# A change to a kernel

A Trainium2 kernel in raw Bass. Each change is traced through the code before it is run; then its result is given, and at the end why.

## The inputs

From the reference program:

~~~python
kernel_name = 'mk_conv_attn_hybrid_d2_conv_nchw1024_r4_29b6e8'
~~~

The reference program's inputs, by name, type and shape:

~~~text
x: float32 [16, 256, 14, 14]
L0_conv_w1: float32 [64, 256, 1, 1]
L0_conv_b1: float32 [64]
L0_conv_g1: float32 [64]
L0_conv_be1: float32 [64]
L0_conv_w2: float32 [64, 64, 3, 3]
L0_conv_b2: float32 [64]
L0_conv_g2: float32 [64]
L0_conv_be2: float32 [64]
L0_conv_w3: float32 [256, 64, 1, 1]
L0_conv_b3: float32 [256]
L0_conv_g3: float32 [256]
L0_conv_be3: float32 [256]
L0_conv_residual_scale: float32 [1]
L1_attn_w_qkv: float32 [256, 768]
L1_attn_w_out: float32 [256, 256]
L1_attn_b_out: float32 [256]
L1_ffn_gate_w: float32 [256, 8]
L1_ffn_gate_b: float32 [8]
L1_ffn_w1: float32 [8, 256, 1024]
L1_ffn_b1: float32 [8, 1024]
L1_ffn_w2: float32 [8, 1024, 256]
L1_ffn_b2: float32 [8, 256]
~~~

## The kernel

This version passes the check below. Parts that the changes do not touch are left out, as marked.

~~~python
from contextlib import ExitStack
import concourse.bass as bass
from concourse import mybir
F32 = mybir.dt.float32
I32 = mybir.dt.int32
FR = mybir.dt.float32r
U32 = mybir.dt.uint32
ALU = mybir.AluOpType
ACT = mybir.ActivationFunctionType
X = mybir.AxisListType.X
B, C, HW, SIDE = 16, 256, 196, 14
TOKENS = B * HW
MID = 64
HALF = HW // 2
TILES = B * 2
# ... lines 16 to 18 left out
E, FF = 8, 1024
BN_EPS = LN_EPS = 1e-5
COLS = -(-TOKENS // 128) + 1
NONE = E * COLS
ROW = C + E + 1
SLOTS = (2 * TOKENS - E) // 128 + E
W1HI, W1LO, W2HI, W2LO = 0, 2 * FF, 4 * FF, 6 * FF
WSET = 8 * FF
BSET = FF + C
UNITS = 2 * E
UW = 2 * FF
EARLY = 2
LAG = {"in": 0, "norm": 1, "qkv": 2, "soft": 3, "ctx": 4, "out": 5, "norm2": 6}
STEPS = {
    "in": {"vec": ["mix0", "mix1"], "act": ["relu0", "relu1", "keep"], "pe": ["turn"]},
    "norm": {"vec": ["stat0", "stat1", "agg0", "agg1"], "act": ["norm0", "norm1", "xT"], "pe": ["xT"], "pool": ["bias"]},
    "qkv": {"pe": ["v", "q", "k"]},
    "soft": {"vec": ["kneg", "qmax", "qsub", "qsum", "qrec", "krec"],
             "act": ["v", "kexp0", "kexp1", "qexp", "kT"], "pe": ["kT"], "pool": ["q"]},
    "ctx": {"vec": ["ctx0", "ctx1"], "act": ["proj"], "pe": ["ctx", "proj"]},
    "out": {"vec": ["add"], "pe": ["out"]},
    "norm2": {"vec": ["stat0", "stat1", "agg0", "agg1"], "act": ["norm0", "norm1", "xT"], "pe": ["xT", "logits"]},
    "root": {"vec": ["eps", "seed", "guess"] + [f"newton{k}{m}" for k in range(3) for m in range(3)] + ["shift"]},
    "route": {"vec": ["bias", "max", "sub", "sum", "top0", "top1", "top2", "top3", "at0", "at1", "at2", "at3",
                      "atf", "den", "den2", "ones", "denr", "both", "count", "comb", "run", "scale",
                      "pos", "prods", "sums", "slots"],
              "act": ["exp"], "pe": ["rank"]},
}
ROUTE_LAG = 8
# ... lines 48 to 53 stand in the diff
def moe_block(nc, x, w1t, w2t, w3t, norms, res_scale, wqkv, wout, bout, gate_w, gate_b, ew1, ew2, eb, out):
    split_w = nc.dram_tensor("split_weights", [E, 128, 2, 2 * UW], F32, kind="Internal").ap()
    norm_rows = nc.dram_tensor("rows_by_expert", [128 * (NONE + 1), ROW], F32, kind="Internal").ap()
    ctx = ExitStack()
    with ctx:
        def sb(name, shape, dt=F32):
            return ctx.enter_context(nc.sbuf_tensor(name, shape, dt))
        def sem(name):
            return ctx.enter_context(nc.semaphore(name))
        img = sb("img", [128, B, 4 * HW])
        vecs = sb("vecs", [128, 3, 3, 2])
        bst = sb("bst", [128, 2, CHUNKS, 6])
        bmv = sb("bmv", [128, 2, 2])
        bn = sb("bn", [128, 8, 2])
        rs = sb("rs", [128, 6])
        coef = sb("coef", [128, 3, 2, 2])
        wq = sb("wq", [128, 2, 3 * C])
        wo = sb("wo", [128, 2, C])
        bo2 = sb("bo2", [HALF, 2, C])
        gw = sb("gw", [128, 2, E])
        gb = sb("gb", [HALF, 4, E])
        ident = sb("ident", [128, 128])
        ones = sb("ones", [HALF, 128])
        upper = sb("upper", [HALF, HALF])
        heads = sb("heads", [128, 128])
        iotf = sb("iotf", [128, 64])
        expert_id = sb("expert_id", [HALF, 4, E])
        expert_row = sb("expert_row", [HALF, 4, E])
        tokid_i = sb("tokid_i", [HALF, TILES], I32)
        xT = sb("xT", [128, 2, 2, HW])
        stt = sb("stt", [HALF, 2, 2, 2, 6])
        mv = sb("mv", [HALF, 2, 2, 2, 2])
        sm = sb("sm", [HALF, 2, 4, 2, 2])
        qr = sb("qr", [HALF, 2, 3, 2 * HEADS])
        kx = sb("kx", [128, 2, 3, 2])
        lg = sb("lg", [HALF, 2, 4, E])
        rt = sb("rt", [HALF, 12, 4, E])
        rv = sb("rv", [HALF, 2, 8, 4])
        top = sb("top", [HALF, 4, 8])
        topi = sb("topi", [HALF, 4, 8], U32)
        topf = sb("topf", [HALF, 2, 4])
        run = sb("run", [HALF, 2, E])
# ... lines 96 to 103 stand in the diff
        tb = sb("tb", [128, 5, 64])
        tbi = sb("tbi", [128, 2, 64], I32)
        packed = sb("packed", [128, 2, SLOTS // 4])
        packedi = sb("packedi", [128, SLOTS // 4], I32)
        last_tile = sb("last_tile", [128, E], I32)
        is_expert = big[:, 1]
        wset = sb("wset", [128, 2 * WSET], FR)
        bset = sb("bset", [128, 2 * BSET])
        wsel = sb("wsel", [128, E])
        meta = sb("meta", [128, 2])
        raw = [wset[:, a * 3 * UW:a * 3 * UW + UW].bitcast(F32) for a in range(2)]
        part_hi = [wset[:, a * 3 * UW + UW:a * 3 * UW + 2 * UW] for a in range(2)]
        part_lo = [wset[:, a * 3 * UW + 2 * UW:(a + 1) * 3 * UW] for a in range(2)]
        with ExitStack() as scope:
            def mem(name, shape, dt=F32):
                return scope.enter_context(nc.sbuf_tensor(name, shape, dt))
            pad = mem("pad", [128, B * 256], FR)
            mid2 = mem("mid2", [128, TOKENS], FR)
            relu = mem("relu", [128, 2, CW])
            w1s = mem("w1s", [128, 2, 128])
            w2s = mem("w2s", [128, 9, MID])
            w2c = mem("w2c", [128, 9, 2, MID], FR)
            cr = mem("cr", [128, 2, CW])
            w3s = mem("w3s", [128, C])
            w3h = mem("w3h", [128, C], FR)
            w3l = mem("w3l", [128, C], FR)
        with ExitStack() as scope:
            def mem(name, shape):
                return scope.enter_context(nc.sbuf_tensor(name, shape, F32))
            rows = mem("rows", [HALF, RING, 2, ROW])
            tc = mem("tc", [128, 2, 2, HW])
            xh = mem("xh", [HALF, 2, 2, C])
            qe = mem("qe", [HALF, 2, 2 * C])
            qn = mem("qn", [HALF, 2, 2 * C])
            ek = mem("ek", [128, 2, 2, HW])
            vT = mem("vT", [128, 3, 2, HW])
            ekt = mem("ekt", [HALF, 2, 2, C])
            cT = mem("cT", [128, 2, 2, 128])
            pr = mem("pr", [128, 2, 2, C])
            xT2 = mem("xT2", [128, 2, 2, HW])
        xr = sb("xr", [128, XR, ROW])
        xrTh = sb("xrTh", [128, 2, C], FR)
        xrTl = sb("xrTl", [128, 2, C], FR)
        hb = sb("hb", [128, 2, FF])
        hTh = sb("hTh", [128, 2, FF], FR)
        hTl = sb("hTl", [128, 2, FF], FR)
        yb = sb("yb", [128, 2, C])
        ys = sb("ys", [128, YS, C])
        ps = ctx.enter_context(nc.psum_tensor("ps", [128, 8, 512], F32))
        psT, psX, psQ, psK, psV = (ps[:, n, :] for n in range(5))
        psE, psC, psL = ps[:, 5, :], ps[:, 6, :], ps[:, 7, :]
        s_x = [sem(f"x_loaded{q}") for q in range(4)]
        s_w1 = sem("conv1_weights_loaded")
        s_wc = sem("conv_weights_loaded")
        s_wa = sem("attention_weights_loaded")
        s_const = sem("constants_built")
        s_conv = sem("conv_products")
        s_cst = sem("conv_stats")
        s_fin = sem("conv_coefficients")
        s_ca = sem("conv_applied")
        s_wh = sem("conv_weights_leading")
        s_wl = sem("conv_weights_rest")
        s_ph = sem("conv_input_leading")
        s_pl = sem("conv_input_rest")
        s_cr = sem("conv_products_of_rest_kept")
        s_cs = sem("conv_products_summed")
        s_sp = sem("softplus_steps")
        S = {st: {en: sem(f"{st}_steps_of_{en}") for en in STEPS[st]} for st in STEPS}
        s_rows = [sem(f"rows_sent_to_experts{a}") for a in range(RING // 2)]
# ... lines 173 to 177 left out
        s_tab = sem("table_steps")
# ... lines 179 to 191 left out
        s_hb = sem("hidden_biased")
# ... lines 193 to 206 left out
        def pad_ends(eng, which):
            eng.wait_ge(s_tab, 1)
            for e in range(which * E // 2, (which + 1) * E // 2):
                at = eng.value_load(pad_at[0:1, e:e + 1], min_val=0, max_val=128 * (NONE - 1))
                eng.dma_start(norm_rows[bass.ds(at, 128), :], padrow[:, :]).then_inc(s_ends[which], 16)
        @block.sync
        def _(sp):
# ... lines 214 to 223 left out
            sp.dma_start(rs[:, 0:1], res_scale.rearrange("(a b) -> a b", a=1).to_broadcast([128, 1])).then_inc(s_wc, 16)
# ... lines 225 to 245 left out
            for j in range(2):
                sp.dma_start(bo2[:, j, :], bout.rearrange("(a n) -> a n", a=1).to_broadcast([HALF, C])).then_inc(s_wa, 16)
            for j in range(4):
                sp.dma_start(gb[:, j, :], gate_b.rearrange("(a n) -> a n", a=1).to_broadcast([HALF, E])).then_inc(s_wa, 16)
            def load_expert(e, end=None):
# ... lines 251 to 260 left out
                sp.dma_start(bset[:, p * BSET:(p + 1) * BSET],
                             eb[e:e + 1, :].to_broadcast([128, BSET])).then_inc(s_w, 16)
            sp.wait_ge(s_const, NCONST)
            sp.dma_start(norm_rows[128 * NONE:128 * (NONE + 1), :], padrow[:, :]).then_inc(s_padw, 16)
# ... lines 265 to 271 left out
            for n in range(SLOTS_A):
# ... lines 273 to 275 left out
                if 0 <= i < B:
                    wait_for(sp, "out", "vec", "add", i)
# ... lines 278 to 286 left out
            sp.wait_ge(s_tab, TAB_STEPS)
            ends = [sp.value_load(last_tile[0:1, e - 2:e - 1], min_val=1, max_val=SLOTS) for e in range(2, E)]
# ... lines 289 to 291 left out
        def _(pool):
# ... lines 293 to 298 left out
            for t, v in ((ident, 0.0), (ones, 1.0), (upper, 1.0), (heads, 1.0), (padrow, 0.0)):
                built(pool.memset(t[:, :], v))
            built(pool.memset(run[:, :, :], 0.0))
# ... lines 302 to 309 left out
            built(pool.affine_select(out=hv, in_=hv, compare_op=ALU.is_ge, fill=0.0,
                                     base=0, pattern=[[-DH, 8], [0, DH]], channel_multiplier=1))
            built(pool.affine_select(out=hv, in_=hv, compare_op=ALU.is_ge, fill=0.0,
                                     base=DH - 1, pattern=[[DH, 8], [0, DH]], channel_multiplier=-1))
            built(pool.affine_select(out=lt[:, :, :], in_=lt[:, :, :], compare_op=ALU.is_ge, fill=0.0,
                                     base=0, pattern=[[1, E], [-1, E]], channel_multiplier=0))
            built(pool.iota(padrow[:, C + E:ROW].bitcast(I32), pattern=[[0, 1]], base=TOKENS, channel_multiplier=1))
            built(pool.tensor_copy(iotf[:, :], iot))
            for j in range(4):
                built(pool.tensor_copy(expert_id[:, j, :], iot[0:HALF, 0:E]))
            for j in range(4):
                built(pool.tensor_scalar(expert_row[:, j, :], expert_id[:, j, :], float(128 * COLS), None, ALU.mult))
            assert count[0] == NCONST
            def split_rest(u):
                a = u % 2
                pool.wait_ge(s_hi, u + 1)
                pool.tensor_tensor(part_lo[a], raw[a], part_hi[a].bitcast(F32), ALU.subtract).then_inc(s_lo, 1)
            pool.wait_ge(s_wh, 2)
            pool.tensor_tensor(w2c[:, :, 1, :], w2s[:, :, :], w2c[:, :, 0, :].bitcast(F32),
                               ALU.subtract).then_inc(s_wl, 1)
            pool.tensor_tensor(w3l[:, :], w3s[:, :], w3h[:, :].bitcast(F32), ALU.subtract).then_inc(s_wl, 1)
# ... lines 331 to 333 left out
            def norm_bias(i):
                wait_for(pool, "norm", "act", "norm1", i)
                t = img[0:HALF, i, 0:2 * C]
                pool.tensor_tensor(t, t, bo2[:, :, :].rearrange("p j d -> p (j d)"), ALU.add).then_inc(S["norm"]["pool"], 1)
            def soft_q(i):
# ... lines 339 to 341 left out
                pool.tensor_tensor(qn[:, p, :].rearrange("p (g d) -> p g d", d=DH),
                                   qe[:, p, :].rearrange("p (g d) -> p g d", d=DH),
                                   qr[:, p, 2, :].unsqueeze(2).to_broadcast([HALF, 2 * HEADS, DH]),
                                   ALU.mult).then_inc(S["soft"]["pool"], 1)
            def send_rows(g, j):
                at = 2 * g % RING + j
                if j == 0:
                    wait_for(pool, "route", "vec", "scale", g)
                    wait_for(pool, "norm2", "act", "norm1", 2 * g + 1)
                    pool.tensor_copy(rows[:, at:at + 2, :, C + E:ROW].bitcast(I32).rearrange("p i j r -> p (i j r)"),
# ... lines 352 to 354 left out
                for h in range(2):
                    for k in range(2):
                        t = 2 * j + h
                        pool.indirect_dma_start(norm_rows, bass.IndirectOffsetOnAxis(slot[:, g % 2, k, t:t + 1], 0),
                                                rows[:, at, h, :], None).then_inc(s_rows[g % (RING // 2)], 16)
            pool.wait_ge(s_wa, 9 * 16)
            for n in range(SLOTS_A):
                if 0 <= n - LAG["norm"] < B:
                    norm_bias(n - LAG["norm"])
                if 0 <= n - LAG["soft"] < B:
# ... lines 365 to 367 left out
            send_rows(B // 2 - 1, 1)
            pool.wait_ge(s_res, 16 * B)
            pool.wait_ge(s_padw, 32)
            def add_rows(i, r):
# ... lines 372 to 375 left out
                pool.indirect_dma_start(out, bass.IndirectOffsetOnAxis(xr[:, r % XR, C + E:ROW].bitcast(U32), 0), ys[:, r % YS, :], None,
                                        compute_op=ALU.add).then_inc(s_add, 16)
# ... lines 378 to 382 left out
        def _(act):
# ... lines 384 to 441 left out
            def norm2_norm(i, n):
                if i >= RING:
                    g = (i - RING) // 2
                    act.wait_ge(s_rows[g % (RING // 2)], 128 * (g // (RING // 2) + 1))
                normalise("norm2", 1, i, n, [rows[:, i % RING, j, 0:C] for j in range(2)])
# ... lines 447 to 450 left out
            def soft_v(i):
                wait_for(act, "qkv", "pe", "v", i)
                wait_for(act, "out", "pe", "out", i - 3)
                act.copy(vT[:, i % 3, :, :].rearrange("p k n -> p (k n)"), psV[:, 0:CW]).then_inc(S["soft"]["act"], 1)
            def soft_exps(i):
# ... lines 456 to 462 left out
                act.activation(qe[:, p, :], qe[:, p, :], ACT.Exp, scale=float(DH) ** -0.5).then_inc(S["soft"]["act"], 1)
# ... lines 464 to 466 left out
                wait_for(act, "ctx", "pe", "ctx", i - 2)
                act.copy(ekt[:, p, :, :].rearrange("p j d -> p (j d)"), psE[0:HALF, :]).then_inc(S["soft"]["act"], 1)
            def ctx_proj(i):
                wait_for(act, "ctx", "pe", "proj", i)
                wait_for(act, "out", "pe", "out", i - 2)
                act.copy(pr[:, i % 2, :, :].rearrange("p k d -> p (k d)"), psE[:, :]).then_inc(S["ctx"]["act"], 1)
            def norm2_xT(i):
                wait_for(act, "norm2", "pe", "xT", i)
                wait_for(act, "norm2", "pe", "logits", i - 2)
                act.copy(xT2[:, i % 2, :, :].rearrange("p k n -> p (k n)"), psL[:, 0:CW]).then_inc(S["norm2"]["act"], 1)
            def route_exp(g):
                wait_for(act, "route", "vec", "sub", g)
                act.activation(rt[:, 0], rt[:, 0], ACT.Exp).then_inc(S["route"]["act"], 1)
            for n in range(SLOTS_A):
                for stage, do in (("soft", soft_v), ("soft", soft_exps), ("in", in_relu),
                                  ("soft", soft_kT), ("norm2", lambda i: norm2_norm(i, n)),
                                  ("norm", lambda i: norm_norm(i, n)), ("in", in_keep), ("ctx", ctx_proj)):
                    if 0 <= n - LAG[stage] < B:
                        do(n - LAG[stage])
                if n >= ROUTE_LAG and n % 2 == 0 and (n - ROUTE_LAG) // 2 < B // 2:
                    route_exp((n - ROUTE_LAG) // 2)
                if n + EARLY < UNITS:
                    split_leading(n + EARLY)
                for stage, do in (("norm", norm_xT), ("norm2", norm2_xT)):
                    if 0 <= n - LAG[stage] < B:
# ... lines 492 to 499 stand in the diff
                act.wait_ge(s_ends[a], 16 * E // 2)
# ... lines 501 to 506 stand in the diff
                              ).then_inc(s_xr[r % XR], 16)
            def turned(i, p):
                act.wait_ge(s_eT, i + 1)
                act.copy(xrTh[:, p, :], ps[:, 0, 0:C]).then_inc(s_xhi, 1)
            def gelu(i, p):
                for h in range(2):
                    act.wait_ge(s_hb, 2 * i + h + 1)
                    act.activation(hb[:, p, h * 512:(h + 1) * 512], hb[:, p, h * 512:(h + 1) * 512],
                                   ACT.Gelu).then_inc(s_ge, 1)
            def turned_hidden(i, p):
                for h in range(2):
                    act.wait_ge(s_hT, 2 * i + h + 1)
                    act.copy(hTh[:, p, h * 512:(h + 1) * 512], ps[:, 3 + h, :]).then_inc(s_hhi, 1)
            def act_slot(m, r):
                st = isinstance(m, int)
                p = r % 2
                if not st or 0 <= m - 2 < SLOTS:
                    turned_hidden(m - 2, p)
                if not st or m < SLOTS:
                    turned(m, p)
                if not st or 0 <= m - 1 < SLOTS:
                    gelu(m - 1, 1 - p)
                if not st or m + 3 < SLOTS:
                    load_rows(m + 3, r + 3)
            for i in range(3):
# ... lines 532 to 535 left out
        def _(pe):
# ... lines 537 to 544 left out
            pv = pad[:, :].rearrange("p (b r c) -> p b r c", b=B, c=16)
# ... lines 546 to 613 left out
            def ctx_ctx(i):
# ... lines 615 to 617 left out
                wait_for(pe, "out", "vec", "add", i - 1)
# ... lines 619 to 623 left out
            def ctx_proj(i):
                p = i % 2
                wait_for(pe, "ctx", "vec", "ctx1", i)
                wait_for(pe, "soft", "act", "kT", min(i + 1, B - 1))
# ... lines 628 to 637 left out
            def norm2_xT(i):
# ... lines 639 to 642 left out
                for k in range(2):
                    for j in range(2):
                        last = pe.transpose(psL[:, k * HW + j * HALF:k * HW + (j + 1) * HALF],
                                            rows[:, i % RING, j, k * 128:(k + 1) * 128], ident[0:HALF, 0:HALF])
                last.then_inc(S["norm2"]["pe"], 1)
            def norm2_logits(i):
                wait_for(pe, "norm2", "act", "xT", i)
                wait_for(pe, "route", "vec", "bias", i // 2 - 1)
                for j in range(2):
                    at = CW + ((i % 2) * 2 + j) * E
                    for k in range(2):
                        last = pe.matmul(psL[0:HALF, at:at + E], xT2[:, i % 2, k, j * HALF:(j + 1) * HALF],
                                         gw[:, k, :], start=(k == 0), stop=(k == 1))
                last.then_inc(S["norm2"]["pe"], 1)
            def route_rank(g):
                wait_for(pe, "route", "vec", "both", g)
                wait_for(pe, "norm", "act", "xT", min(2 * g + ROUTE_LAG, B - 1))
                pe.matmul(psX[0:HALF, CW:CW + 32], upper[:, :], rt[:, 4].rearrange("p t e -> p (t e)"),
                          start=True, stop=False)
                for t in range(3):
                    pe.matmul(psX[0:HALF, CW + (t + 1) * E:CW + 32], ones[:, 0:HALF],
                              rt[:, 4, t:t + 1, :].to_broadcast([HALF, 3 - t, E]), start=False, stop=False)
                pe.matmul(psX[0:HALF, CW:CW + 32], ones[:, 0:HALF],
                          run[:, g % 2, :].unsqueeze(1).to_broadcast([HALF, 4, E]),
                          start=False, stop=True).then_inc(S["route"]["pe"], 1)
            for n in range(SLOTS_A):
# ... lines 669 to 674 stand in the diff
                        do(n - LAG[stage])
                if n >= ROUTE_LAG + 2 and n % 2 == 0 and n < SLOTS_A:
                    route_rank((n - ROUTE_LAG - 2) // 2)
                for stage, lag, do in (("norm2", 1, norm2_logits), ("soft", 0, soft_kT), ("ctx", 0, ctx_ctx), ("qkv", 0, qkv_q),
                                       ("in", 0, in_turn), ("ctx", 0, ctx_proj), ("qkv", 0, lambda i: qkv_kv(i, psK, C, "kexp1")),
                                       ("norm", 0, norm_xT), ("norm2", 0, norm2_xT)):
                    if 0 <= n - LAG[stage] - lag < B:
                        do(n - LAG[stage] - lag)
            def x_turn(i, b, late):
                pe.wait_ge(s_xr[b], (i // XR + 1) * 16 if isinstance(i, int) else late)
                if not isinstance(i, int) or i >= 1:
                    pe.wait_ge(s_xlo, i)
                for k in range(2):
                    last = pe.transpose(ps[:, 0, k * 128:(k + 1) * 128], xr[:, b, k * 128:(k + 1) * 128], ident[:, :])
                last.then_inc(s_eT, 1)
            def products(dst, hi, lo, parts, column, to_rest, width):
                for k in range(parts):
                    for n, (rows_k, rest) in enumerate(((hi, 0), (hi, to_rest), (lo, 0))):
                        last = pe.matmul(dst, rows_k[:, k * 128:(k + 1) * 128], wset[:, bass.ds(column(k) + rest, width)],
                                         start=(k == 0 and n == 0), stop=(k == parts - 1 and n == 2))
                return last
            def expert_of(i):
                return pe.value_load(tbi[0:1, 0, bass.ds(i, 1)], min_val=0, max_val=E - 1)
            def experts_of(g):
                six = pe.value_load(packedi[0:1, bass.ds(g, 1)], min_val=0, max_val=8 ** 6 - 1)
                return [(six >> (3 * n)) & (E - 1) for n in range(6)]
# ... lines 701 to 724 left out
            pe.wait_ge(s_tab, TAB_STEPS)
            def pe_slot(m, b, before=None, e=None, late=None):
# ... lines 727 to 732 left out
                if not st or m < SLOTS:
                    x_turn(m, b, late)
# ... lines 735 to 747 left out
        def _(dve):
# ... lines 749 to 757 left out
            def coefficients(m, parts, halves, mult=None):
# ... lines 759 to 764 left out
                chain(V.tensor_scalar(v, var, BN_EPS, None, ALU.add))
                chain(V.tensor_scalar(y.bitcast(I32), v.bitcast(I32), 1, -1, ALU.logical_shift_right, ALU.bitwise_xor))
                chain(V.tensor_tensor(d, mean, vecs[P, m, 0, H], ALU.add))
                chain(V.tensor_scalar(y.bitcast(I32), y.bitcast(I32), MAGIC, None, ALU.add))
                for n in range(3):
                    chain(V.tensor_tensor(t, y, y, ALU.mult))
                    chain(V.scalar_tensor_tensor(out=t, in0=t, scalar=-0.5, in1=v, op0=ALU.mult, op1=ALU.mult))
                    chain(V.scalar_tensor_tensor(out=y, in0=t, scalar=1.5, in1=y, op0=ALU.add, op1=ALU.mult))
                V.tensor_tensor(d, vecs[P, m, 0, H], d, ALU.subtract)
                chain(V.tensor_tensor(coef[P, m, 0, H], y, vecs[P, m, 1, H], ALU.mult))
                chain(V.tensor_tensor(d, d, coef[P, m, 0, H], ALU.mult))
                last = V.tensor_tensor(coef[P, m, 1, H], d, vecs[P, m, 2, H], ALU.add)
                if mult is not None:
                    chain(last)
                    last = V.tensor_scalar(coef[P, m, :, :], coef[P, m, :, :], mult, None, ALU.mult)
# ... lines 780 to 785 left out
            pv = pad[:, :].rearrange("p (b r c) -> p b r c", b=B, c=16)
            dve.wait_ge(s_const, 1)
            for c in range(CHUNKS):
# ... lines 789 to 793 left out
                V.tensor_tensor(inside[MID:128], src[MID:128], inside[MID:128].bitcast(F32),
                                ALU.subtract).then_inc(s_pl, 1)
            V.scalar_tensor_tensor(out=rs[:, 1:2], in0=rs[:, 0:1], scalar=-1.0, in1=rs[:, 0:1], op0=ALU.mult,
                                   op1=ALU.max).then_inc(s_sp, 1)
            dve.wait_ge(s_sp, 2)
            V.tensor_scalar(rs[:, 3:4], rs[:, 2:3], 1.0, None, ALU.add).then_inc(s_sp, 1)
            for c in range(CHUNKS):
                dve.wait_ge(s_conv, CHUNKS + c + 1)
                dve.wait_ge(s_cr, c + 1)
                V.tensor_tensor(ps_chunk(c, MID), ps_chunk(c, MID), cr[0:MID, c % 2, :], ALU.add).then_inc(s_cs, 1)
# ... lines 804 to 806 left out
            for c in range(CHUNKS):
# ... lines 808 to 811 left out
                V.tensor_tensor(mid2[MID:128, c * CW:(c + 1) * CW], relu[0:MID, c % 2, :], hi.bitcast(F32),
                                ALU.subtract).then_inc(s_pl, 1)
# ... lines 814 to 818 left out
            V.scalar_tensor_tensor(out=rs[:, 5:6], in0=rs[:, 0:1], scalar=0.0, in1=rs[:, 4:5], op0=ALU.max,
                                   op1=ALU.add).then_inc(s_sp, 1)
# ... lines 821 to 828 left out
            def in_mix(i):
                p = i % 2
                wait_for(dve, "in", "pe", "turn", i - 2)
                for k in range(2):
                    V.scalar_tensor_tensor(out=tc[:, p, k, :], in0=img[:, i, (2 + k) * HW:(3 + k) * HW],
                                           scalar=coef[:, 2, 0, k:k + 1], in1=img[:, i, k * HW:(k + 1) * HW],
                                           op0=ALU.mult, op1=ALU.add).then_inc(S["in"]["vec"], 1)
# ... lines 836 to 846 left out
            def inverse_roots(n, lo, hi):
# ... lines 848 to 852 left out
                if n >= 3:
                    wait_for(dve, "norm", "act", "norm1", min(n - 3, B - 1))
                    wait_for(dve, "norm2", "act", "norm1", n - 2 - LAG["norm2"])
                root(V.tensor_scalar(v, mv[:, W, q, :, 1], LN_EPS, None, ALU.add))
                yield
                dve.wait_ge(S["root"]["vec"], r[0])
                root(V.tensor_scalar(y.bitcast(I32), v.bitcast(I32), 1, -1, ALU.logical_shift_right, ALU.bitwise_xor))
                yield
                dve.wait_ge(S["root"]["vec"], r[0])
                root(V.tensor_scalar(y.bitcast(I32), y.bitcast(I32), MAGIC, None, ALU.add))
                for _ in range(3):
                    yield
                    dve.wait_ge(S["root"]["vec"], r[0])
                    root(V.tensor_tensor(t, y, y, ALU.mult))
                    yield
                    dve.wait_ge(S["root"]["vec"], r[0])
                    root(V.scalar_tensor_tensor(out=t, in0=t, scalar=-0.5, in1=v, op0=ALU.mult, op1=ALU.mult))
                    yield
                    dve.wait_ge(S["root"]["vec"], r[0])
                    root(V.scalar_tensor_tensor(out=y, in0=t, scalar=1.5, in1=y, op0=ALU.add, op1=ALU.mult))
                yield
                dve.wait_ge(S["root"]["vec"], r[0])
                root(V.scalar_tensor_tensor(out=m, in0=mv[:, W, q, :, 0], scalar=-1.0, in1=y,
                                            op0=ALU.mult, op1=ALU.mult))
            def soft_maxes(i):
# ... lines 878 to 880 left out
                V.tensor_reduce(kx[:, p, 0, :], psK[:, 0:CW].rearrange("p (h n) -> p h n", h=2), X,
# ... lines 882 to 884 left out
                V.tensor_reduce(qr[:, p, 0, :], q, X, ALU.max).then_inc(S["soft"]["vec"], 1)
# ... lines 886 to 888 left out
                V.tensor_tensor(qe[:, p, :].rearrange("p (g d) -> p g d", d=DH), q,
                                qr[:, p, 0, :].unsqueeze(2).to_broadcast([HALF, 2 * HEADS, DH]),
                                ALU.subtract).then_inc(S["soft"]["vec"], 1)
                fill()
            def soft_sums(i):
                p = i % 2
                wait_for(dve, "soft", "act", "qexp", i)
                V.tensor_reduce(qr[:, p, 1, :], qe[:, p, :].rearrange("p (g d) -> p g d", d=DH), X,
                                ALU.add).then_inc(S["soft"]["vec"], 1)
# ... lines 898 to 902 left out
            def ctx_ctx(i):
# ... lines 904 to 906 left out
                for h in range(2):
                    V.scalar_tensor_tensor(out=cT[:, p, h, :], in0=psC[:, h * 128:(h + 1) * 128],
                                           scalar=kx[:, p, 2, h:h + 1], in1=heads[:, :],
                                           op0=ALU.mult, op1=ALU.mult).then_inc(S["ctx"]["vec"], 1)
            def out_add(i):
                wait_for(dve, "out", "pe", "out", i)
                wait_for(dve, "norm", "pool", "bias", i)
                V.tensor_tensor(img[0:HALF, i, 0:2 * C], psC[0:HALF, :], img[0:HALF, i, 0:2 * C],
                                ALU.add).then_inc(S["out"]["vec"], 1)
            def split_rest(u):
                a = u % 2
                dve.wait_ge(s_hi, u + 1)
                V.tensor_tensor(part_lo[a], raw[a], part_hi[a].bitcast(F32), ALU.subtract).then_inc(s_lo_vec, 1)
            r = [0]
            def over(v, k=E):
                return v.unsqueeze(2).to_broadcast([HALF, 4, k])
            L, ones2, both, comb, pos = rt[:, 0], rt[:, 2:4], rt[:, 4], rt[:, 5], rt[:, 6]
            def step(name, g, reads=None):
                if reads is not None:
                    wait_for(dve, "route", "vec", reads, g)
                assert after("route", "vec", name, g) == done_r[0] + 1
# ... lines 928 to 930 left out
            def route_choose(g):
# ... lines 932 to 934 left out
                V.tensor_tensor(L, psL[0:HALF, CW:CW + 32].rearrange("p (t e) -> p t e", e=E), gb[:, :, :],
                                ALU.add).then_inc(*sig)
                yield
                sig = step("max", g, "bias")
                V.tensor_reduce(v[:, 0, :], L, X, ALU.max).then_inc(*sig)
                yield
                sig = step("sub", g, "max")
                V.tensor_tensor(L, L, over(v[:, 0, :]), ALU.subtract).then_inc(*sig)
            def route_top(g):
# ... lines 944 to 946 left out
                V.tensor_reduce(v[:, 1, :], L, X, ALU.add).then_inc(*sig)
                yield
# ... lines 949 to 951 left out
                yield
# ... lines 953 to 955 left out
                yield
# ... lines 957 to 959 left out
                V.scalar_tensor_tensor(out=v[:, 3, :], in0=v[:, 1, :], scalar=1e-9, in1=top[:, :, 0],
                                       op0=ALU.mult, op1=ALU.add).then_inc(*sig)
                yield
                sig = step("den2", g, "den")
                V.tensor_tensor(v[:, 3, :], v[:, 3, :], top[:, :, 1], ALU.add).then_inc(*sig)
                sig = step("ones", g)
                V.tensor_tensor(ones2, expert_id[:, :, :].unsqueeze(1).to_broadcast([HALF, 2, 4, E]),
                                topf[:, :, :].unsqueeze(3).to_broadcast([HALF, 2, 4, E]), ALU.is_equal).then_inc(*sig)
                yield
# ... lines 969 to 971 left out
                sig = step("both", g, "ones")
                V.tensor_tensor(both, rt[:, 2], rt[:, 3], ALU.add).then_inc(*sig)
                yield
                sig = step("count", g, "both")
                V.tensor_reduce(v[:, 5:7, :].rearrange("p a t -> p (a t)"), both.rearrange("p t e -> p e t"), X,
                                ALU.add).then_inc(*sig)
                sig = step("comb", g)
                V.tensor_tensor(comb, L, both, ALU.mult).then_inc(*sig)
                yield
                sig = step("run", g, "count")
                V.tensor_tensor(run[:, (g + 1) % 2, :], run[:, g % 2, :], v[:, 5:7, :].rearrange("p a t -> p (a t)"),
                                ALU.add).then_inc(*sig)
                rw = rows[:, (2 * g) % RING:(2 * g) % RING + 2, :, :].rearrange("p i j r -> p (i j) r")
                sig = step("scale", g, "comb")
                V.tensor_tensor(rw[:, :, C:C + E], comb, over(v[:, 4, :]), ALU.mult).then_inc(*sig)
            def route_slots(g):
                v = rv[:, g % 2]
                wait_for(dve, "route", "pe", "rank", g)
                sig = step("pos", g)
                V.tensor_tensor(pos, psX[0:HALF, CW:CW + 32].rearrange("p (t e) -> p t e", e=E),
                                expert_row[:, :, :], ALU.add).then_inc(*sig)
                yield
                sig = step("prods", g, "pos")
                V.tensor_tensor(rt[:, 7:9], pos.unsqueeze(1).to_broadcast([HALF, 2, 4, E]), ones2,
                                ALU.mult).then_inc(*sig)
                yield
                sig = step("sums", g, "prods")
                V.tensor_reduce(v[:, 5:7, :], rt[:, 7:9], X, ALU.add).then_inc(*sig)
                yield
                if g >= 2:
                    dve.wait_ge(s_rows[(g - 2) % (RING // 2)], 128 * ((g - 2) // (RING // 2) + 1))
                sig = step("slots", g, "sums")
                V.tensor_copy(slot[:, g % 2], v[:, 5:7, :]).then_inc(*sig)
            tab = [0]
            def link(ins):
                ins.then_inc(s_tab, 1)
                tab[0] += 1
# ... lines 1009 to 1061 stand in the diff
                t5 = tb[:, 0, 0:SLOTS + 4].rearrange("p (g t) -> p g t", t=4)
                N4 = SLOTS // 4
                link(V.tensor_copy(packed[:, 0, 1:N4], t5[:, 1:N4, 0]))
                yield
                dve.wait_ge(s_tab, tab[0])
                for n in range(1, 6):
                    src = t5[:, 1:N4, n] if n < 4 else t5[:, 2:N4 + 1, n - 4]
                    link(V.scalar_tensor_tensor(out=packed[:, n % 2, 1:N4], in0=src, scalar=float(8 ** n),
                                                in1=packed[:, (n + 1) % 2, 1:N4], op0=ALU.mult, op1=ALU.add))
                    yield
                    dve.wait_ge(s_tab, tab[0])
                link(V.tensor_copy(packedi[:, 1:N4], packed[:, 1, 1:N4]))
                yield
                dve.wait_ge(s_tab, tab[0])
                link(V.tensor_tensor(is_expert, tb[:, 4, :].unsqueeze(2).to_broadcast([128, 64, E]),
                                     iotf[:, 0:E].unsqueeze(1).to_broadcast([128, 64, E]), ALU.is_equal))
                yield
                dve.wait_ge(s_tab, tab[0])
            for n in range(SLOTS_A):
                i = {stage: n - LAG[stage] for stage in LAG}
                on = {stage: 0 <= i[stage] < B for stage in LAG}
                g = (n - ROUTE_LAG) // 2
                pair = 0 <= g < B // 2
                if n % 2 == 1 and pair:
                    chains[1] = route_top(g)
                if on["norm"]:
                    wait_for(dve, "in", "act", "keep", i["norm"])
                    stats("norm", 0, i["norm"], n)
                if on["norm2"]:
                    wait_for(dve, "out", "vec", "add", i["norm2"])
# ... lines 1092 to 1124 left out
            assert tab[0] == TAB_STEPS, tab[0]
            def turned_hidden(i, p):
                for h in range(2):
                    dve.wait_ge(s_hhi, 2 * i + h + 1)
                    part = slice(h * 512, (h + 1) * 512)
                    V.tensor_tensor(hTl[:, p, part], ps[:, 3 + h, :], hTh[:, p, part].bitcast(F32),
                                    ALU.subtract).then_inc(s_hlo, 1)
            def turned(i, p, e):
                dve.wait_ge(s_w, e * LOAD_E + LOAD_E)
                dve.wait_ge(s_xhi, i + 1)
                V.tensor_tensor(xrTl[:, p, :], ps[:, 0, 0:C], xrTh[:, p, :].bitcast(F32), ALU.subtract).then_inc(s_xlo, 1)
            def expert_of(i):
                return dve.value_load(tbi[0:1, 0, bass.ds(i, 1)], min_val=0, max_val=E - 1)
            def experts_of(g):
                six = dve.value_load(packedi[0:1, bass.ds(g, 1)], min_val=0, max_val=8 ** 6 - 1)
                return [(six >> (3 * n)) & (E - 1) for n in range(6)]
            def bias_hidden(i, p, e):
                off = (e & 1) * BSET
                for h in range(2):
                    dve.wait_ge(s_h, 2 * i + h + 1)
                    V.tensor_tensor(hb[:, p, h * 512:(h + 1) * 512], ps[:, 1 + h, :],
                                    bset[:, bass.ds(off + h * 512, 512)], ALU.add).then_inc(s_hb, 1)
            def finish(i, p, b, e):
                off = (e & 1) * BSET
                dve.wait_ge(s_yp, i + 1)
                V.tensor_tensor(yb[:, p, :], ps[:, 5, 0:C], bset[:, bass.ds(off + FF, C)], ALU.add).then_inc(s_y1, 1)
# ... lines 1151 to 1154 left out
                V.tensor_scalar(ys[:, b % YS, :], yb[:, p, :], meta[:, p:p + 1], None, ALU.mult).then_inc(s_y, 1)
            def keep_row_ends(i, p, b, late):
                dve.wait_ge(s_xr[b], (i // XR + 1) * 16 if isinstance(i, int) else late)
# ... lines 1158 to 1161 left out
                V.tensor_tensor(wsel[:, :], xr[:, b, C:C + E],
                                is_expert[:, bass.ds(i, 1), :].rearrange("p a e -> p (a e)"), ALU.mult).then_inc(s_ws, 1)
                dve.wait_ge(s_ws, i + 1)
                V.tensor_reduce(meta[:, p:p + 1], wsel[:, :], X, ALU.add).then_inc(s_meta, 1)
            def vec_slot(m, b, before=None, e=None, now=None, late=None):
                st, p = isinstance(m, int), b % 2
                if before is None:
                    e = expert_of(m - 1) if 0 <= m - 1 < SLOTS else None
                    before = expert_of(m - 2) if m >= 2 else None
                    now = expert_of(m) if m < SLOTS else None
                if not st or 0 <= m - 2 < SLOTS:
                    turned_hidden(m - 2, p)
                if not st or m < SLOTS:
                    turned(m, p, now)
                if e is not None:
                    bias_hidden(m - 1, 1 - p, e)
                if not st or 0 <= m - 2 < SLOTS:
                    finish(m - 2, p, b + XR - 2, before)
                if not st or m < SLOTS:
                    keep_row_ends(m, p, b, late)
            for m in range(4):
                vec_slot(m, m % XR)
            for g in range(1, SLOTS // 4):
                of = experts_of(g)
                for q in range(4):
                    vec_slot(4 * g + q, (4 * g + q) % XR, of[q], of[q + 1], of[q + 2])
            vec_slot(SLOTS, 0)
            vec_slot(SLOTS + 1, 1)
NCONST = 25
WPARTS = 4
# ... lines 1192 to 1198 stand in the diff
           L1_attn_b_out, L1_ffn_gate_w, L1_ffn_gate_b, L1_ffn_w1, L1_ffn_b1, L1_ffn_w2, L1_ffn_b2):
    import numpy as np
    import concourse.bacc as bacc
    from concourse.bass_utils import run_bass_kernel_spmd
    vectors = [[L0_conv_b1, L0_conv_g1, L0_conv_be1], [L0_conv_b2, L0_conv_g2, L0_conv_be2],
               [L0_conv_b3, L0_conv_g3, L0_conv_be3]]
    norms = np.zeros((128, 3, 3, 2), np.float32)
    for n, v in enumerate(vectors[0]):
        norms[0:MID, 0, n, 0] = norms[MID:128, 0, n, 0] = np.asarray(v)
        norms[0:MID, 1, n, 0] = norms[MID:128, 1, n, 0] = np.asarray(vectors[1][n])
    for n, v in enumerate(vectors[2]):
        norms[:, 2, n, :] = np.asarray(v).reshape(2, 128).T
    values = [
        np.asarray(x).reshape(B, C, HW),
        np.asarray(L0_conv_w1).reshape(MID, C).T,
        np.asarray(L0_conv_w2).transpose(2, 3, 1, 0),
        np.asarray(L0_conv_w3).reshape(C, MID).T, norms,
        L0_conv_residual_scale, L1_attn_w_qkv, L1_attn_w_out, L1_attn_b_out,
        L1_ffn_gate_w, L1_ffn_gate_b, L1_ffn_w1, L1_ffn_w2,
        np.concatenate([np.asarray(L1_ffn_b1), np.asarray(L1_ffn_b2)], axis=1),
    ]
    nc = bacc.Bacc("TRN2", target_bir_lowering=False, num_devices=1)
    arrays, args = {}, []
    for name, value in zip(_NAMES, values):
        a = np.ascontiguousarray(value)
        arrays[f"in_{name}"] = a
# ... lines 1225 to 1229 left out
    return np.ascontiguousarray(tokens.reshape(B, HW, C).transpose(0, 2, 1)).reshape(B, C, SIDE, SIDE)
~~~

## The check

Each version is built for the chip and then run in the instruction-level simulator with its race detector on. The run must end, and the outputs must be finite and agree with the reference within bounds. A version can fail by a data race, a semaphore race, a deadlock, NaN or inf, wrong values, a read of memory that it has not written, or a refusal by the build. The simulator fills memory that was never written with NaN and refuses most reads of bytes that still belong to an earlier tile. The race detector takes semaphore waits and drains, with what follows from them, as order. Queue order serves between TensorE's matmuls and transposes, except in the row-tile case below; on another engine it does not order a compute instruction's write after an earlier compute instruction's read, whatever the distance. It also counts as data races, when nothing orders them, two engines on one PSUM bank and 32-partition quadrant, reads included; two matmuls from different row tiles of one tiling mode into one bank and quadrant; and two Pool instructions in which different Q7 cores both read or both write the same 16 partitions, the cores being counted from each operand's start partition. A wait on an engine's compute instruction covers its earlier compute instructions. Most reads of SBUF or PSUM bytes last written under another tensor's name are refused, padding included.

## Change 1, to the kernel above

~~~diff
--- before.py
+++ after.py
@@ -48,6 +48,7 @@
 SLOTS_A = B + 9
 RING = 8
 XR, YS = 8, 4
+SOON = 4
 def after(stage, engine, name, i):
     steps = STEPS[stage][engine]
     return i * len(steps) + steps.index(name) + 1
@@ -96,8 +97,11 @@
         slot = sb("slot", [HALF, 2, 2, 4], U32)
         padrow = sb("padrow", [128, ROW])
         pad_at = sb("pad_at", [HALF, E], I32)
-        cnti = sb("cnti", [128, E], I32)
-        ntl = sb("ntl", [128, 2, E])
+        cnti = sb("cnti", [128, 2, E], I32)
+        ntl = sb("ntl", [128, 6, E])
+        whole = sb("whole", [128, SOON, E])
+        late = sb("late", [128, SOON])
+        latei = sb("latei", [128, SOON], I32)
         lt = sb("lt", [128, E, E])
         big = sb("big", [128, 2, 64, E])
         iot = big[:, 0].rearrange("p a e -> p (a e)")[:, 0:64].bitcast(I32)
@@ -492,8 +496,8 @@
                         do(n - LAG[stage])
             act.activation(rs[:, 2:3], rs[:, 1:2], ACT.Gelu)
             pad_ends(act, 1)
-            act.wait_ge(s_tab, TAB_STEPS)
-            for a in range(RING // 2):
+            act.wait_ge(s_tab, TAB_ROWS)
+            for a in range(RING // 2 - 1):
                 act.wait_ge(s_rows[a], 128 * len(range(a, B // 2, RING // 2)))
             act.wait_ge(s_padw, 32)
             for a in range(2):
@@ -501,6 +505,9 @@
             blocks = norm_rows.rearrange("(c p) r -> c p r", p=128)
             def load_rows(i, r):
                 column = act.value_load(tbi[0:1, 1, bass.ds(i, 1)], min_val=0, max_val=NONE)
+                if i <= SOON:
+                    act.wait_ge(s_rows[RING // 2 - 1], 256 if i == SOON else
+                                act.value_load(latei[0:1, i:i + 1], min_val=128, max_val=256))
                 if not isinstance(i, int) or i >= XR:
                     act.wait_ge(s_go, i - XR + 2 + YS)
                 act.dma_start(xr[:, r % XR, :], blocks[bass.ds(column, 1), :, :].rearrange("c p r -> (c p) r")
@@ -669,6 +676,7 @@
                 if n == SLOTS_A - 1:
                     wait_for(pe, "route", "vec", "run", B // 2 - 1)
                     wait_for(pe, "soft", "act", "v", B - 1)
+                    pe.matmul(psV[:, E:2 * E], ones[:, :], run[:, (B // 2 + 1) % 2, :], start=True, stop=True)
                     pe.matmul(psV[:, 0:E], ones[:, :], run[:, (B // 2) % 2, :], start=True, stop=True).then_inc(s_cntp, 1)
                 for stage, do in (("out", out_out), ("qkv", lambda i: qkv_kv(i, psV, 2 * C, "v"))):
                     if 0 <= n - LAG[stage] < B:
@@ -1009,53 +1017,56 @@
             def tile_table():
                 dve.wait_ge(s_cntp, 1)
                 link(V.tensor_tensor(pad_at[:, :], psV[0:HALF, 0:E], expert_row[:, 0, :], ALU.add))
-                link(V.tensor_scalar(cnti[:, :], psV[:, 0:E], 127.0, None, ALU.add))
-                yield
-                dve.wait_ge(s_tab, tab[0])
-                link(V.tensor_scalar(cnti[:, :], cnti[:, :], 7, None, ALU.logical_shift_right))
-                yield
-                dve.wait_ge(s_tab, tab[0])
-                link(V.tensor_scalar(ntl[:, 0, :], cnti[:, :], 1.0, None, ALU.max))
+                link(V.tensor_scalar(cnti[:, 0, :], psV[:, 0:E], 127.0, None, ALU.add))
+                link(V.tensor_scalar(cnti[:, 1, :], psV[:, E:2 * E], 0.0, None, ALU.add))
+                yield
+                dve.wait_ge(s_tab, tab[0])
+                link(V.tensor_scalar(cnti[:, :, :], cnti[:, :, :], 7, None, ALU.logical_shift_right))
+                yield
+                dve.wait_ge(s_tab, tab[0])
+                link(V.tensor_scalar(ntl[:, 0, :], cnti[:, 0, :], 1.0, None, ALU.max))
+                link(V.tensor_copy(ntl[:, 2, :], cnti[:, 1, :]))
                 yield
                 dve.wait_ge(s_tab, tab[0])
                 link(V.tensor_tensor(big[:, 0, 0:E, :], lt[:, :, :], ntl[:, 0, :].unsqueeze(1).to_broadcast([128, E, E]), ALU.mult))
+                link(V.tensor_scalar(ntl[:, 3, :], ntl[:, 0, :], -1.0, float(COLS), ALU.mult, ALU.add))
+                link(V.tensor_tensor(ntl[:, 4, :], ntl[:, 2, :], ntl[:, 0, :], ALU.subtract))
                 yield
                 dve.wait_ge(s_tab, tab[0])
                 link(V.tensor_reduce(ntl[:, 1, :], big[:, 0, 0:E, :], X, ALU.add))
-                yield
-                dve.wait_ge(s_tab, tab[0])
-                link(V.tensor_copy(last_tile[:, :], ntl[:, 1, :]))
                 yield
                 dve.wait_ge(s_tab, tab[0])
                 link(V.tensor_tensor(big[:, 0], iotf[:, 0:64].unsqueeze(2).to_broadcast([128, 64, E]),
                                      ntl[:, 1, :].unsqueeze(1).to_broadcast([128, 64, E]), ALU.is_ge))
+                link(V.tensor_tensor(ntl[:, 5, :], ntl[:, 1, :], ntl[:, 4, :], ALU.add))
+                yield
+                dve.wait_ge(s_tab, tab[0])
+                link(V.tensor_tensor(big[:, 1], big[:, 0], ntl[:, 3, :].unsqueeze(1).to_broadcast([128, 64, E]), ALU.mult))
+                link(V.tensor_tensor(whole[:, :, :], iotf[:, 0:SOON].unsqueeze(2).to_broadcast([128, SOON, E]),
+                                     ntl[:, 5, :].unsqueeze(1).to_broadcast([128, SOON, E]), ALU.is_ge))
+                yield
+                dve.wait_ge(s_tab, tab[0])
+                link(V.tensor_reduce(tb[:, 2, :], big[:, 1], X, ALU.add))
+                link(V.tensor_tensor(whole[:, :, :], whole[:, :, :], big[:, 0, 0:SOON, :], ALU.subtract))
+                yield
+                dve.wait_ge(s_tab, tab[0])
+                link(V.tensor_tensor(tb[:, 3, :], iotf[:, 0:64], tb[:, 2, :], ALU.add))
+                link(V.tensor_reduce(late[:, :], whole[:, :, :], X, ALU.add))
+                yield
+                dve.wait_ge(s_tab, tab[0])
+                link(V.tensor_scalar(tbi[:, 1, :], tb[:, 3, :], float(NONE), None, ALU.min))
+                link(V.tensor_scalar(latei[:, :], late[:, :], 128.0, 128.0, ALU.mult, ALU.add))
+                assert tab[0] == TAB_ROWS, tab[0]
                 yield
                 dve.wait_ge(s_tab, tab[0])
                 link(V.tensor_reduce(tb[:, 1, :], big[:, 0], X, ALU.add))
-                yield
-                dve.wait_ge(s_tab, tab[0])
-                link(V.tensor_tensor(big[:, 1], big[:, 0], ntl[:, 0, :].unsqueeze(1).to_broadcast([128, 64, E]), ALU.mult))
-                yield
-                dve.wait_ge(s_tab, tab[0])
-                link(V.tensor_reduce(tb[:, 2, :], big[:, 1], X, ALU.add))
-                yield
-                dve.wait_ge(s_tab, tab[0])
-                link(V.tensor_tensor(tb[:, 3, :], iotf[:, 0:64], tb[:, 2, :], ALU.subtract))
-                yield
-                dve.wait_ge(s_tab, tab[0])
-                link(V.scalar_tensor_tensor(out=tb[:, 3, :], in0=tb[:, 1, :], scalar=float(COLS), in1=tb[:, 3, :],
-                                            op0=ALU.mult, op1=ALU.add))
-                yield
-                dve.wait_ge(s_tab, tab[0])
-                link(V.tensor_scalar(tbi[:, 1, :], tb[:, 3, :], float(NONE), None, ALU.min))
+                link(V.tensor_copy(last_tile[:, :], ntl[:, 1, :]))
                 yield
                 dve.wait_ge(s_tab, tab[0])
                 link(V.tensor_scalar(tb[:, 4, :], tb[:, 1, :], float(E - 1), None, ALU.min))
                 yield
                 dve.wait_ge(s_tab, tab[0])
                 link(V.tensor_copy(tbi[:, 0, :], tb[:, 4, :]))
-                yield
-                dve.wait_ge(s_tab, tab[0])
                 link(V.tensor_copy(tb[:, 0, 2:SLOTS + 2], tb[:, 4, 0:SLOTS]))
                 yield
                 dve.wait_ge(s_tab, tab[0])
@@ -1192,7 +1203,8 @@
 LOAD_E = 16 * (WPARTS + 1)
 NCW = 6
 MAGIC = 0x5F3759DF + 1
-TAB_STEPS = 25
+TAB_ROWS = 20
+TAB_STEPS = 33
 _NAMES = ["x", "w1t", "w2t", "w3t", "norms", "res_scale", "wqkv", "wout", "bout", "gate_w", "gate_b", "ew1", "ew2", "eb"]
 def kernel(x, L0_conv_w1, L0_conv_b1, L0_conv_g1, L0_conv_be1, L0_conv_w2, L0_conv_b2, L0_conv_g2, L0_conv_be2,
            L0_conv_w3, L0_conv_b3, L0_conv_g3, L0_conv_be3, L0_conv_residual_scale, L1_attn_w_qkv, L1_attn_w_out,
~~~

### Trace

1. Hunks in order.
 - Constants: `SOON = 4`.
 - Buffers: `cnti` becomes [128, 2, E], `ntl` [128, 6, E]. New `whole` [128, 4, 8], `late` [128, 4], `latei` [128, 4] int32.
 - ScalarE after routing: waits `s_tab` for `TAB_ROWS`, and only `s_rows[0..2]`.
 - `load_rows`: for i <= 4, a wait on `s_rows[3]` for 128 or 256 from `latei`, or 256 at i = 4.
 - TensorE: an extra matmul into `psV[:, 8:16]` from `run[:, 1]`.
 - `tile_table`: rewritten, feeding `whole`, `late`, `latei`.
 - Counts: `TAB_ROWS = 20`, `TAB_STEPS = 33`.

2. Step counts. Links: pad_at 1, cnti 2 and 3, shift 4, max 5, copy 6, big 7, ntl3 8, ntl4 9, ends 10, is_ge 11, ntl5 12, big1 13, whole 14, tb2 15, whole 16, tb3 17, late 18, tbi1 19, latei 20. The assertion holds. Then tb1 21, last_tile 22, tb4 23, tbi0 24, tb0 25, packed 26, the five 31, packedi 32, is_expert 33. Both constants agree.

3. Is each table operand complete when read? Links 8 and 9 read `ntl[:,0]` and `ntl[:,2]`, written at 5 and 6 and waited for. Link 11 overwrites `big[:,0]` after the wait for 10, its reader. Link 12 reads `ntl[:,1]` (10) and `ntl[:,4]` (9), both waited for. Link 16 rewrites `whole` after 14. Link 25 reads `tb[:,4]` (23), waited for before 24. Link 33 rewrites `big[:,1]` long after 15 read it. No unordered pair here.

4. Is the arithmetic right? After g = 7 the total is in `run[:,0]`; `run[:,1]` is the count after g = 6. `(B // 2 + 1) % 2` = 1, so columns 8:16 hold counts without the last group. The column t + sum of (COLS − nt) over finished experts equals the old formula. `ntl[:,5]` is start + whole tiles, so `whole` minus `big[:,0]` is 1 exactly where start + whole <= t < end. `latei` is 128 for a tile filled by groups 0 to 6, otherwise 256. Ranks follow group order, so the data of an early tile is complete.

5. The two `psV` matmuls share a bank, each with `start=True`. The PSUM page of the Trainium skill says such a start clears bits, not data. The columns are disjoint and neither group accumulates later. `s_cntp` is on the last matmul, and TensorE completes matmuls in order; the DVE read is covered.

6. Semaphore values. One `send_rows` pair issues 2·2·2 = 8 DMAs, 128 per group. `s_rows[3]` gets 128 from g = 3 and 128 from g = 7. Can g = 7 increments meet the wait for 128? `norm2_norm(14)` has g = 3 and waits `s_rows[3]` >= 128; Pool issues g = 7 only after `"norm2", "act", "norm1"` of image 15. Group 3 is therefore finished first. `s_rows[0..2]` are waited to 256, covering groups 0, 4, 1, 5, 2, 6. Only group 7 can now be outstanding while tiles 0 to 3 are loaded.

7. Could a load read HBM bytes that group 7 writes? An early tile is full before group 7, whose slots lie beyond it in that expert or in another expert's columns. A late tile waits for 256. Closed for `norm_rows`.

8. The removed wait also guarded SBUF. What does group 7 read? `rows[:, at, h, :]` with `at = 2 * g % RING + j` = 6 and 7. `rows` lives in the second scope, which closes before `xr` is allocated. Separate space is impossible: the permanent tensors come to about 153.9 KB (img 50,176, wset 65,536, bset 10,240 and the rest), the second scope 53,600 bytes, and `xr` to `ys` 43,296. Together about 250 KB exceeds the 224 KiB partition, so the last set reuses the scope's bytes.
 With the scope, the growth of about 0.3 KB leaves about 207.9 KB plus padding against about 212,800 bytes; it fits.

9. Offsets from the scope's base, taking allocation in code order. `rows`: each image is 2·265·4 = 2,120 bytes, so images 6 and 7 occupy 12,720 to 16,960. The later tensors: `xr` 0 to 8,480; `xrTh` to 10,528; `xrTl` to 12,576; `hb` 12,576 to 20,768. All starts are multiples of 32. `xr[0..3]` covers images 0 and 1 (g = 4, waited). `xrTh` and `xrTl` cover images 4 and 5 (g = 6, waited). `hb[:, 0]`, 12,576 to 16,672, covers most of images 6 and 7, the sources of group 7.

10. Who writes `hb[:, 0]` first? `vec_slot(1)` calls `bias_hidden(0, 0, e)`, which writes `hb[:, p, h * 512:(h + 1) * 512]` after `s_h`. Before it, `turned(1)` waits `s_xhi` >= 2, so ScalarE has passed loads 0 to 3. With every `latei` at 128 those waits promise group 3 only. The first unconditional 256 is in `load_rows(4)`, at the end of `act_slot(1)`, after `gelu(0)`, which itself waits for `s_hb` from `bias_hidden(0)`. So that wait always comes after the write.

11. Does anything else order group 7's reads before this DVE write? `route_slots(7)` precedes the scatter, and its wait is for g = 5. Pool's issue of the DMAs is not completion; completion is on `s_rows[3]`. PE's printed wait is `TAB_STEPS`, DVE's are `s_w`, `s_xhi`, `s_h`; none carries group 7's completion. Some lines of PE, DVE and the weight loads are left out and are not guessed at. In the version before, ScalarE's four `s_rows` waits preceded every load and carried this order.

12. Are tiles 0 to 3 all early in the run? 6,272 choices over 8 experts average 784 each, 686 before group 7, that is 5 whole tiles. Expert 0 needs at least 512 for all four to be early. If one of the four is late, ScalarE waits 256 before `turned(1)` and the hazard disappears. The routing counts are not printed, but a balanced gate takes the early branch.

13. Remaining places. For i < 4 `latei[0:1, i:i+1]` stays inside four columns, and ScalarE reads `latei` after `TAB_ROWS`. Moving to 20 steps leaves only `tbi[:,0]` and later buffers unfinished, which ScalarE does not read. The lines that call `act_slot` are partly left out; DVE's are integers. No waiting cycle appears, since Pool's group 7 does not need the expert phase.

14. Weighing: values, counts and semaphores hold. The overlay of `hb` on `rows[:, 6..7]` lost its guard when tiles 0 to 3 need no late rows. The forecast is a data race between group 7's scatter reads and `bias_hidden(0)`; the doubts are the routing balance and the unseen waits.

Verdict before the run: it fails with a data race (chance of passing: 27 in 100).

### Result

The version failed with a data race.

~~~text
RaceCondition: Single-core race (core 0)
WRITE(hb) without proper synchronization with prior op READ(rows) that updates rows_sent_to_experts3 to 144, but this WRITE only waited on rows_sent_to_experts3 >= 128. The prior op is SDMA packets on SWDGE queue 0 (qPoolDynamic) engines 0,1,2,3,4,5,6,7,8,9,10,11,12,13 (#56 on engine 0).
Prior Instruction I-724 :  PL DMACopy out=[dt.float32@rows_by_expert_set:[[265, 26752], [1, 265]]] in=[dt.float32@rows_set+3180:[[4240, 98], [1, 265]], dt.uint32@slot_set+8:[[16, 98], [1, 1]], R[Pool_last_index_722]] queue=qPoolDynamic mode=Copy oob_is_err=True cce_op=AluOpType.bypass single_packet=False ant_dge_precooked=False  update:S[rows_sent_to_experts3]+=16
Current Instruction I-18299 : DVE TensorTensor out=[dt.float32@hb_set:[[2048, 128], [1, 512]]] in=[dt.float32@ps_set+512:[[4096, 128], [1, 512]], dt.float32@bset_set:R[DVE_tmp_18306][[2560, 128], [1, 512]]] op=AluOpType.add  update:S[hidden_biased]++1
~~~

## Trying a fix

Steps 9 to 11 found this fault: I-724 is group 7's first scatter (`rows_set+3180`, image 6, raising the count to 144), and I-18299 is `bias_hidden(0)` writing `hb[:, 0]`, ordered only after 128. That write needs DVE's own wait for 256.

~~~diff
--- before.py
+++ after.py
@@ -1186,4 +1186,6 @@
                     turned(m, p, now)
                 if e is not None:
+                    if m == 1:
+                        dve.wait_ge(s_rows[RING // 2 - 1], 256)
                     bias_hidden(m - 1, 1 - p, e)
                 if not st or 0 <= m - 2 < SLOTS:
~~~

At 256 all sixteen scatters of groups 3 and 7 have finished reading `rows`, so every `hb` write follows them, and `gelu(0)` inherits that order through `s_hb`. `xr`, `xrTh` and `xrTl` end at byte 12,576, below image 6. Pool's group 7 needs nothing printed from the expert phase, so no cycle is expected. Counts and space stay unchanged. The remaining risk is a later fault hidden by this one or resting on left-out lines. Chance of passing: 87 in 100.

The patched version passed the check.

The run confirms that the 256 wait closes the reported race and adds no deadlock; it was not run on a chip. It cures the fault. It gives up overlap of group 7's scatters with `bias_hidden(0)` and what follows it; the early loads stay. "needs DVE's own wait" is too strong: a 256 wait on ScalarE before `turned(1, p)` raises `s_xhi` would also reach that write, through DVE's `turned`.

## Why change 1 failed

The deciding rule, from the DMA page of the Trainium skill, is that only the full completion count shows a DMA is done; 128 promises group 3 alone. Before the change, ScalarE's loop waited for all four `s_rows` totals ahead of any `load_rows`, and so guarded the SBUF source too. A chip could be harmed as well: the scatter could copy hidden values into `norm_rows` (not run).

The trace in hindsight. Step 10 decided it, on the layout of steps 8 and 9. Three details of the trace are off without touching the verdict. Step 11's list of printed waits omits `s_xr` and `s_xlo` in `x_turn` and `s_xr` in `keep_row_ends`, none of which carries group 7's completion. Step 12's "needs at least 512" overlooks an expert 0 whose total is an exact number of tiles with none in group 7, after which the next expert can fill early tiles. Step 13's "only `tbi[:,0]` and later buffers" leaves out links 21 to 23, `tb[:, 1]`, `last_tile` and `tb[:, 4]`, which are also unfinished after 20 steps. Step 12's "a balanced gate takes the early branch" was a guess, as the routing counts are not printed; the message's wait of only 128 confirms the early branch for this run. Step 11 left open the unseen lines of PE, DVE and the weight loads; the message shows that none carried group 7's completion to that write. Step 9 assumed allocation in code order; the reported clash of `hb` with image 6 of `rows` agrees with it. Step 13 leaned on the unseen callers of `act_slot`; the patched version ran to its end without a deadlock.

To carry over. When a wait on DMA completions is weakened, moved or dropped, for example because the consumer needs fewer of the written rows, check also what the same wait guarded at the DMA's source: for each later write to those SBUF bytes, whatever tensor it names, find what now orders it after the DMA's completion.
